# A change to a kernel

A Trainium2 kernel in Tile. Each change is traced through the code before it is run; then its result is given, and at the end why.

## The inputs

From the reference program:

~~~python
kernel_name = 'mk_macaron_d1_jaxref_r4_628b62'
_drawn_inputs = setup_inputs
def setup_inputs(seed: int=0):
    np.random.seed(seed)
    _w = jnp.asarray
    def _L0_attn_setup():
        import jax, jax.numpy as jnp
        import numpy as np
        N_HEAD = 16
        EPS = 1e-05
        ROPE_BASE = 10000.0
        key = jax.random.key(seed)
        ks = jax.random.split(key, 6)
        B, T, C = (2, 512, 256)
        s = 0.02
        return {'x': jax.random.normal(ks[0], (B, T, C), dtype=jnp.float32), 'wq': jax.random.normal(ks[1], (C, C), dtype=jnp.float32) * s, 'wk': jax.random.normal(ks[2], (C, C), dtype=jnp.float32) * s, 'wv': jax.random.normal(ks[3], (C, C), dtype=jnp.float32) * s, 'wproj': jax.random.normal(ks[4], (C, C), dtype=jnp.float32) * s, 'g_rms': jnp.ones((C // N_HEAD,), dtype=jnp.float32)}
    _L0_attn_in = _L0_attn_setup()
    def _L0_ffn_setup():
        import jax, jax.numpy as jnp
        import numpy as np
        D_MODEL = 256
        EXPERT_DIM = 1024
        N_EXPERTS = 8
        CAP_FACTOR = 0.5
        key = jax.random.key(seed)
        ks = jax.random.split(key, 7)
        inp = {'input': jax.random.normal(ks[0], (4, 1024, D_MODEL), dtype=jnp.float32), 'w_switch': jax.random.normal(ks[1], (D_MODEL, N_EXPERTS), dtype=jnp.float32) * 0.02, 'b_switch': jnp.zeros((N_EXPERTS,), jnp.float32), 'w1': jax.random.normal(ks[2], (N_EXPERTS, D_MODEL, EXPERT_DIM), dtype=jnp.float32) * 0.02, 'b1': jnp.zeros((N_EXPERTS, EXPERT_DIM), jnp.float32), 'w2': jax.random.normal(ks[3], (N_EXPERTS, EXPERT_DIM, D_MODEL), dtype=jnp.float32) * 0.02, 'b2': jnp.zeros((N_EXPERTS, D_MODEL), jnp.float32)}
        return inp
    _L0_ffn_in = _L0_ffn_setup()
    _d = {'L0_attn_x': _L0_attn_in['x'], 'L0_attn_wq': _L0_attn_in['wq'], 'L0_attn_wk': _L0_attn_in['wk'], 'L0_attn_wv': _L0_attn_in['wv'], 'L0_attn_wproj': _L0_attn_in['wproj'], 'L0_attn_g_rms': _L0_attn_in['g_rms'], 'L0_ffn_w_switch': _L0_ffn_in['w_switch'], 'L0_ffn_b_switch': _L0_ffn_in['b_switch'], 'L0_ffn_w1': _L0_ffn_in['w1'], 'L0_ffn_b1': _L0_ffn_in['b1'], 'L0_ffn_w2': _L0_ffn_in['w2'], 'L0_ffn_b2': _L0_ffn_in['b2']}
    _x0 = _d['L0_attn_x']
    _d['L0_attn_x'] = jax.random.normal(jax.random.fold_in(jax.random.key(seed), 1), (8, 1024, 256), dtype=_x0.dtype)
    del _x0
    return _d
def setup_inputs(seed=0):
    import zlib
    import numpy as np
    out = dict(_drawn_inputs(seed))
    spreads = {'L0_attn_g_rms': (1.0, 0.6),
     'L0_ffn_b_switch': (0.0, 0.1),
     'L0_ffn_b1': (0.0, 0.1),
     'L0_ffn_b2': (0.0, 0.1)}
    factors = {'L0_attn_wq': 4.119, 'L0_attn_wk': 4.151, 'L0_attn_wv': 2.873}
    for name, (base, spread) in spreads.items():
        noise = np.random.default_rng([zlib.crc32(name.encode()), seed]).standard_normal(out[name].shape)
        drawn = base * np.exp(spread * noise) if base else spread * noise
        out[name] = jnp.asarray(drawn.astype(out[name].dtype))
    for name, factor in factors.items():
        out[name] = (out[name] * factor).astype(out[name].dtype)
    return out
~~~

## The kernel

This version passes the check below. Parts that the changes do not touch are left out, as marked.

~~~python
from itertools import chain
import concourse.bass as bass
import concourse.tile as tile
from concourse import mybir
from concourse.masks import make_identity
F32 = mybir.dt.float32
F32R = mybir.dt.float32r
F16 = mybir.dt.float16
BF16 = mybir.dt.bfloat16
I32 = mybir.dt.int32
U32 = mybir.dt.uint32
AF = mybir.ActivationFunctionType
ALU = mybir.AluOpType
AX = mybir.AxisListType
PSUM = bass.MemoryType.PSUM
DRAM = bass.MemoryType.DRAM
P = 128
B = 8
T = 1024
D = 256
NTOK = B * T
NT = T // P
E = 8
HID = 1024
NJ = HID // P
CAP = NTOK // (2 * E)
NST = CAP // P
NSLOT = E * NST
EPS = 1e-5
BIG = 1.0e5
NH = 16
HD = 16
VH = HD + 1
CG = 32
NG = NH * CG // P
# ... lines 36 to 42 stand in the diff
    for _ in steps:
        pass
def staggered(gens, every):
    gens = list(gens)
    live, n = [], 0
    while gens or live:
        if gens and (n % every == 0 or not live):
            live.append(gens.pop(0))
        for g in list(live):
            try:
                next(g)
# ... lines 54 to 57 left out
class Block:
    def __init__(self, nc, tc, a, ctx):
        self.nc, self.tc, self.a = nc, tc, a
        self.cp = ctx.enter_context(tc.tile_pool(name="const", bufs=1))
        self.dp = ctx.enter_context(tc.tile_pool(name="dram", bufs=1, space=DRAM))
        self.constants()
    def constants(self):
        nc, cp, a = self.nc, self.cp, self.a
        nc.scalar.preload_act_table_set("natural_log_exp_and_others")
        self.ident = cp.tile([P, P], F32, name="ident")
        make_identity(nc, self.ident)
        self.ones = cp.tile([P, P], BF16, name="ones")
        nc.vector.memset(self.ones, 1.0)
        self.tri = cp.tile([P, P], BF16, name="tri")
        nc.vector.memset(self.tri, 1.0)
        nc.gpsimd.affine_select(
            self.tri, self.tri, pattern=[[1, P]], compare_op=ALU.is_ge,
            fill=0.0, base=0, channel_multiplier=-1,
        )
        ii = cp.tile([P, P], I32, name="ii")
        nc.gpsimd.iota(ii, pattern=[[1, P]], base=0, channel_multiplier=0)
        self.iota = cp.tile([P, P], BF16, name="iota")
        nc.vector.tensor_copy(self.iota, ii)
        self.iota32 = cp.tile([P, NSLOT], F32, name="iota32")
        nc.vector.tensor_copy(self.iota32, ii[:, :NSLOT])
        self.tidx = cp.tile([P, B * NT], F32, name="tidx")
        nc.vector.tensor_scalar(self.tidx, ii[:, : B * NT], 1.0, None, ALU.add)
        self.down = cp.tile([P, NT, E], F32, name="down")
        self.base = cp.tile([P, NT, E], F32, name="base")
# ... lines 87 to 96 left out
        self.bsw = cp.tile([P, E], F32, name="bsw")
# ... lines 98 to 115 left out
    def ln_stats(self, pool, x, n, tag, res):
        nc = self.nc
        st = pool.tile([P, n, 6], F32, tag=tag + "st", name=tag + "st")
        mv = pool.tile([P, n, 2], F32, tag=tag + "mv", name=tag + "mv")
        for i in range(n):
            nc.vector.bn_stats(st[:, i], x[:, i])
            nc.vector.bn_aggr(mv[:, i], st[:, i])
            if i % 4 == 3 and i + 1 < n:
                yield
        ve = pool.tile([P, n], F32, tag=tag + "ve", name=tag + "ve")
        nc.vector.tensor_scalar(ve, mv[:, :, 1], EPS, None, ALU.add)
        y = self.rsqrt_start(pool, ve, [P, n], tag)
        yield
        self.rsqrt_end(pool, ve, y, [P, n], tag)
        res.extend((mv, y))
    def shift(self, pool, mv, rs, n, tag):
        nb = pool.tile([P, n], F32, tag=tag + "nb", name=tag + "nb")
        self.nc.vector.scalar_tensor_tensor(nb, mv[:, :, 0], -1.0, rs, ALU.mult, ALU.mult)
        return nb
    def normalize_act(self, out, x, nb, rs, i):
        self.nc.scalar.activation(
            out, x[:, i], AF.Identity, scale=rs[:, i : i + 1], bias=nb[:, i : i + 1]
        )
    def normalize(self, out, x, mv, rs, i):
        return self.nc.vector.tensor_scalar(
            out, x[:, i], mv[:, i, 0:1], rs[:, i : i + 1], ALU.subtract, ALU.mult
        )
    def split(self, hi, lo, src, busy=False):
        if busy:
            self.nc.vector.tensor_copy(hi, src)
        else:
            self.nc.scalar.copy(hi, src)
        self.nc.vector.tensor_tensor(lo, src, hi.bitcast(F32), ALU.subtract)
    def mm3(self, out, lhs, rhs, start, stop):
        (lh, ll), (rh, rl) = lhs, rhs
        mm = self.nc.tensor.matmul
        mm(out, lh, rh, start=start, stop=False)
        mm(out, lh, rl, start=False, stop=False)
        mm(out, ll, rh, start=False, stop=stop)
    def route_begin(self, pool):
        self.runc = pool.tile([P, E], F32, name="runc")
        self.acc = pool.tile([P, 2 * NSLOT], F32, name="acc")
        self.route_reset()
# ... lines 159 to 175 stand in the diff
            for k in range(2):
                for c in range(2):
                    o = (2 * k + c) * CG
                    nc.tensor.matmul(
                        pl[o : o + CG], self.wsw[:, c], xt[:, c, k], start=True, stop=True, skip_group_check=True
# ... lines 181 to 187 stand in the diff
                    self.normalize(xn[:, k], x8, mv, rs, pair * 2 + k)
                else:
                    self.normalize_act(xn[:, k], x8, nb, rs, pair * 2 + k)
            yield
            pt = psp.tile([P, 2, 2, P], F32, tag=tags[0], name="rt")
            for k in range(2):
                for c in range(2):
                    nc.tensor.transpose(pt[:, c, k], xn[:, k, c * P : (c + 1) * P], self.ident)
            xt = pool.tile([P, 2, 2, P], F32, tag="rxT", name="rxT", bufs=2 + self.rb // 4)
            copy(xt, pt)
            yield
            if before:
                logits(*before)
# ... lines 201 to 288 stand in the diff
    def route_end(self, pool):
        nc = self.nc
        f = pool.tile([P, NSLOT], F32, tag="idxf", name="idxf")
        nc.vector.tensor_scalar(f, self.acc[:, :NSLOT], float(P), float(-P), ALU.mult, ALU.add)
        nc.vector.tensor_tensor(f, f, self.acc[:, NSLOT:], ALU.add)
        rd = pool.tile([P, NSLOT], U32, tag="rd", name="rd")
        nc.vector.tensor_scalar(rd, f, 0.0, None, ALU.max)
        nc.vector.tensor_scalar(self.acc[:, :NSLOT], self.acc[:, :NSLOT], 0.5, BIG, ALU.is_lt, ALU.mult)
        wr = pool.tile([P, NSLOT], U32, tag="wr", name="wr")
        nc.vector.tensor_tensor(f, f, self.acc[:, :NSLOT], ALU.add)
        nc.vector.tensor_copy(wr, f)
        return rd, wr
    def route_all(self, src, dst, width=4, begin=None):
        nc, tc = self.nc, self.tc
        self.rb = 2 * width
        with tc.tile_pool(name="ra", bufs=width, reuse_waits="tile") as pool, tc.tile_pool(name="rap", bufs=4, space=PSUM, reuse_waits="tile") as psp:
            def group(g):
# ... lines 306 to 312 stand in the diff
    def weights(self, e):
        nc, a, pool = self.nc, self.a, self.wx
        w1 = pool.tile([P, 2, HID], F32, tag="w1", name="w1", bufs=1)
        nc.sync.dma_start(w1, a["w1"][e].rearrange("(c p) h -> p c h", p=P))
        w2 = pool.tile([P, NJ, D], F32, tag="w2", name="w2", bufs=1)
        nc.sync.dma_start(w2, a["w2"][e].rearrange("(j p) d -> p j d", p=P))
        yield
        w1h = pool.tile([P, 2, HID], F32R, tag="w1h", name="w1h", bufs=2)
        w1l = pool.tile([P, 2, HID], F32R, tag="w1l", name="w1l", bufs=2)
        w2h = pool.tile([P, NJ, D], F32R, tag="w2h", name="w2h", bufs=2)
        w2l = pool.tile([P, NJ, D], F32R, tag="w2l", name="w2l", bufs=2)
        self.w[e] = w1h, w1l, w2h, w2l
        for c in range(2):
            for f in range(2):
                s = slice(f * HID // 2, (f + 1) * HID // 2)
                self.split(w1h[:, c, s], w1l[:, c, s], w1[:, c, s])
                yield
        for f in range(4):
            s = slice(f * NJ // 4, (f + 1) * NJ // 4)
            self.split(w2h[:, s], w2l[:, s], w2[:, s])
            yield
    def rows(self, pool, psp, src, rd, e):
        nc = self.nc
        xg = pool.tile([P, NST, D], F32, tag="xg", name="xg", bufs=2)
        for s in range(NST):
            k = e * NST + s
            ins = nc.gpsimd.indirect_dma_start(
                out=xg[:, s], out_offset=None, in_=src,
# ... lines 341 to 343 left out
            if e == 1:
                self.tc.add_manual_dep(
                    ins.ins, self.first,
                    mybir.DependencyInfo(mybir.DependencyClass.Sync, mybir.DependencyReason.DATA), reason="rows of expert 0 first",
# ... lines 348 to 350 left out
        yield from self.ln_stats(pool, xg, NST, "e", stats)
        mv, rs = stats
# ... lines 353 to 359 left out
        xh = pool.tile([P, 2, NST, P], F32R, tag="xh", name="xh", bufs=2)
        xl = pool.tile([P, 2, NST, P], F32R, tag="xl", name="xl", bufs=2)
        for c in range(2):
            pt = psp.tile([P, NST, P], F32, tag="t", name="et", bufs=1)
# ... lines 364 to 379 left out
    def experts(self, src, dst, rd, wr, begin=None):
        nc, tc = self.nc, self.tc
        with tc.tile_pool(name="ex", bufs=2, reuse_waits="tile") as pool, \
                tc.tile_pool(name="exp", bufs=2, space=PSUM, reuse_waits="tile") as psp:
# ... lines 384 to 387 left out
            def second(e, j, h, py):
                w2h, w2l = self.w[e][2:]
                hh, hl = h
                for s in range(NST):
                    ss = slice(s * P, (s + 1) * P)
# ... lines 393 to 409 left out
                if e == E - 1:
                    before, *mid, last = writes[-NST - 1 :]
                    sync = mybir.DependencyInfo(mybir.DependencyClass.Sync, mybir.DependencyReason.DATA)
                    for m, ins in enumerate(mid[1:]):
                        for o in mid[: m + 1]:
                            tc.declare_no_dep(ins, o, reason="different rows")
                        tc.add_manual_dep(ins, before.name, sync, reason="rows of the experts before")
                    for ins in mid:
                        tc.add_manual_dep(last, ins.name, sync, reason="readers wait for the last")
            for e in range(E):
                fill = iter(())
                if e + 1 < E:
                    fill = chain(self.weights(e + 1), self.rows(pool, psp, src, rd, e + 1))
                (w1h, w1l, _, _), (xh, xl, _) = self.w[e], self.x[e]
                py = [psp.tile([P, 2, D], F32, tag=f"y{z}", name=f"py{z}", bufs=2) for z in range(2)]
                for j in range(NJ):
# ... lines 426 to 436 left out
                    wait.append((e, j, (hh, hl), py))
                    if len(wait) > 2:
                        second(*wait.pop(0))
                    for _ in range(3):
                        next(fill, None)
                run(fill)
            for w in wait:
                second(*w)
    def attn_constants(self, cp):
# ... lines 446 to 453 left out
        nc.vector.tensor_tensor(same, g, gc, ALU.is_equal)
# ... lines 455 to 459 left out
        with self.tc.tile_pool(name="wload", bufs=1, reuse_waits="tile") as wp:
            self.rc, self.rs = self.rope_tables(cp, wp, gc, "f")
# ... lines 462 to 465 left out
            self.split(self.wqh, self.wql, w)
            self.split(self.wph, self.wpl, wo)
    def rope_tables(self, cp, tmp, g, tag):
        nc = self.nc
        tab = tmp.tile([P, 2, NT, HD], F32, name="tab" + tag)
        nc.sync.dma_start(tab, self.a["rope"].rearrange("s (t p) d -> p s t d", p=P))
        rc = cp.tile([P, NT, HD], F32, name="rc" + tag)
        rs = cp.tile([P, NT, HD], F32, name="rs" + tag)
        nc.vector.tensor_tensor(rc, tab[:, 0], g.unsqueeze(1).to_broadcast([P, NT, HD]), ALU.mult)
        for h in range(2):
            o = slice(h * HD // 2, (h + 1) * HD // 2)
            i = slice((1 - h) * HD // 2, (2 - h) * HD // 2)
            nc.vector.tensor_tensor(
                rs[:, :, o], tab[:, 1, :, o], g[:, i].unsqueeze(1).to_broadcast([P, NT, HD // 2]), ALU.mult
            )
# ... lines 481 to 487 stand in the diff
        vt = vtt[:, :, : NH * VH].rearrange("p t (h w) -> p t h w", w=VH)
# ... lines 489 to 511 stand in the diff
                if k == 0:
                    yield
        x4s, xT, rs = {}, {}, {}
        def front(pair):
            half, o = pair // 2, pair % 2 * 2
            if o == 0:
                x4 = pool.tile([P, 4, D], F32, tag="ax4", name="ax4", bufs=1)
                t0 = b * T + half * 4 * P
                nc.sync.dma_start(x4, src[t0 : t0 + 4 * P, :].rearrange("(t p) d -> p t d", p=P))
# ... lines 521 to 531 stand in the diff
            yield
            pt = psw.tile([P, 2, 2, P], F32, tag="w", name="apt")
            for k in range(2):
                for c in range(2):
                    nc.tensor.transpose(pt[:, c, k], xn[:, k, c * P : (c + 1) * P], self.ident)
# ... lines 537 to 543 stand in the diff
            xh, xl = xT.pop(pair)
            ss = pool.tile([P, 2, 32], F32, tag="ss", name="ss")
            rots = []
            for k in range(2):
                i = pair * 2 + k
                pqk = psw.tile([P, 512], F32, tag="w", name="pqk")
                for c in range(2):
                    self.mm3(pqk, (xh[:, c, k], xl[:, c, k]),
                             (self.wqh[:, c, :512], self.wql[:, c, :512]), c == 0, c == 1)
                yield
# ... lines 554 to 556 left out
                rot = pool.tile([P, 32, HD], F32, tag="rot", name="rot", bufs=2)
                nc.vector.tensor_tensor(
                    rot, pqk.rearrange("p (h d) -> p h d", d=HD),
                    self.rc[:, i].unsqueeze(1).to_broadcast([P, 32, HD]), ALU.mult,
                )
                sw = pool.tile([P, 32, 2, HD // 2], F32, tag="sw", name="sw", bufs=1)
                nc.vector.tensor_tensor(
                    sw, u[:, :, ::-1],
                    self.rs[:, i].rearrange("p (two d) -> p two d", two=2).unsqueeze(1).to_broadcast([P, 32, 2, 8]),
                    ALU.mult,
                )
                pv = psw.tile([P, D], F32, tag="w", name="pv")
                for c in range(2):
                    self.mm3(pv, (xh[:, c, k], xl[:, c, k]),
                             (self.wqh[:, c, 512:], self.wql[:, c, 512:]), c == 0, c == 1)
                yield
                nc.vector.tensor_tensor(rot, rot, sw.rearrange("p h two d -> p h (two d)"), ALU.add)
                nc.vector.tensor_reduce(
# ... lines 575 to 589 stand in the diff
        ps = [pss.tile([P, 512], F32, tag="s", name="ps") for _ in range(2)]
        for k in range(2):
            r = slice(k * 64, k * 64 + 64)
            nc.tensor.matmul(
                ps[k], qkT[r, 8 + q, kt * P : (kt + 1) * P], qkT[r, q, n * 512 : (n + 1) * 512],
                start=True, stop=True,
            )
        for k in range(2):
            nc.scalar.activation(p[:, k], ps[k], AF.Exp, scale=0.25 / (QS * QS))
        return p
    def products(self, pv, b, g, kt, ps):
        vt = self.qkv[b][1]
        for j in range(GH):
            h = g * GH + j
            self.nc.tensor.matmul(
# ... lines 605 to 637 stand in the diff
            nc.sync.dma_start(xr, src[t0 : t0 + 2 * P, :].rearrange("(t p) d -> p t d", p=P))
            pt = psw.tile([P, 2, 2, P], F32, tag="w", name="ypt")
            for k in range(2):
                for c in range(2):
                    nc.tensor.transpose(
                        pt[:, c, k], x8[:, pair * 2 + k, c * P : (c + 1) * P], self.ident
                    )
            yield
            yh = pool.tile([P, 2, 2, P], F32R, tag="axh", name="yh", bufs=2)
            yl = pool.tile([P, 2, 2, P], F32R, tag="axl", name="yl", bufs=2)
            self.split(yh, yl, pt, busy)
            yield
            po = psw.tile([P, 2, D], F32, tag="w", name="po")
# ... lines 651 to 706 stand in the diff
        nc = self.nc
        fb = pool.tile([P, 1], BF16, name="flagb")
        nc.vector.tensor_scalar(fb, self.fine, -1.0, 1.0, ALU.mult, ALU.add)
        fi = pool.tile([1, 1], I32, name="flagi")
        with self.pool("flp", space=PSUM) as psp:
            ps = psp.tile([1, 1], F32, name="flagp")
            nc.tensor.matmul(ps, fb, self.ones[:, :1], start=True, stop=True)
            nc.vector.tensor_copy(fi, ps)
        return nc.values_load(fi[:, :], min_val=0, max_val=P)
    def attn_general(self, src, dst):
        nc, tc = self.nc, self.tc
        with tc.For_i(0, NTOK, T) as t0:
            with tc.tile_pool(name="gt", bufs=2) as pool, tc.tile_pool(name="gk", bufs=1) as keep, \
                    tc.tile_pool(name="gs", bufs=2, space=PSUM) as pss, \
                    tc.tile_pool(name="gw", bufs=4, space=PSUM) as psw:
                rct, rst = self.rope_tables(keep, keep, self.g, "g")
                x8 = keep.tile([P, NT, D], F32, name="gx8")
                nc.sync.dma_start(x8, src[bass.ds(t0, T), :].rearrange("(t p) d -> p t d", p=P))
                stats = []
                run(self.ln_stats(keep, x8, NT, "g", stats))
                mv, rs = stats
                qk = keep.tile([P, NT, 32, HD], F32, name="gqk")
                v = keep.tile([P, NT, D], F32, name="gv")
                for i in range(NT):
                    xn = pool.tile([P, D], F32, tag="gxn", name="gxn")
                    nc.vector.tensor_scalar(
                        xn, x8[:, i], mv[:, i, 0:1], rs[:, i : i + 1], ALU.subtract, ALU.mult
                    )
                    pt = psw.tile([P, 2, P], F32, tag="w", name="gpt")
                    for c in range(2):
                        nc.tensor.transpose(pt[:, c], xn[:, c * P : (c + 1) * P], self.ident)
                    xh = pool.tile([P, 2, P], F32R, tag="gxh", name="gxh")
                    xl = pool.tile([P, 2, P], F32R, tag="gxl", name="gxl")
                    self.split(xh, xl, pt)
                    pqk = psw.tile([P, 32, HD], F32, tag="w", name="gpqk")
                    pv = psw.tile([P, D], F32, tag="w", name="gpv")
                    for c in range(2):
                        self.mm3(pqk.rearrange("p h d -> p (h d)"), (xh[:, c], xl[:, c]),
# ... lines 745 to 751 left out
                    ss = pool.tile([P, 32], F32, tag="gss", name="gss")
# ... lines 753 to 768 left out
                y8 = keep.tile([P, NT, D], F32, name="gy8")
                for h in range(NH):
                    qT = pool.tile([HD, 2, T], F32, tag="gqT", name="gqT")
                    for z in range(2):
                        for f in range(2):
                            pt = psw.tile([HD, 4, P], F32, tag="w", name="gqt")
# ... lines 775 to 777 left out
                    for i in range(NT):
                        ps = pss.tile([P, T], F32, tag="s", name="gps")
# ... lines 780 to 789 left out
                        nc.scalar.activation(
                            p, ps, AF.Exp, bias=nm, scale=0.25 / (QS * QS), accum_out=den
                        )
                        pT = pool.tile([P, NT, P], F32, tag="gpT", name="gpT")
                        for f in range(2):
                            pt = psw.tile([P, 4, P], F32, tag="w", name="gpp")
                            for k in range(4):
                                nc.tensor.transpose(pt[:, k], p[:, (f * 4 + k) * P : (f * 4 + k + 1) * P], self.ident)
                            nc.scalar.copy(pT[:, f * 4 : f * 4 + 4], pt)
                        py = psw.tile([P, HD], F32, tag="w", name="gpy")
# ... lines 800 to 803 left out
                        nc.vector.reciprocal(den, den)
                        nc.vector.tensor_scalar(y8[:, i, h * HD : (h + 1) * HD], py, den, None, ALU.mult)
                for i in range(NT):
                    pt = psw.tile([P, 2, P], F32, tag="w", name="gyt")
                    for c in range(2):
                        nc.tensor.transpose(pt[:, c], y8[:, i, c * P : (c + 1) * P], self.ident)
                    yh = pool.tile([P, 2, P], F32R, tag="gxh", name="gyh")
                    yl = pool.tile([P, 2, P], F32R, tag="gxl", name="gyl")
                    self.split(yh, yl, pt)
                    po = psw.tile([P, D], F32, tag="w", name="gpo")
                    for c in range(2):
                        self.mm3(po, (yh[:, c], yl[:, c]), (self.wph[:, c], self.wpl[:, c]), c == 0, c == 1)
                    nc.vector.tensor_tensor(x8[:, i], po, x8[:, i], ALU.add)
                nc.sync.dma_start(dst[bass.ds(t0, T), :].rearrange("(t p) d -> p t d", p=P), x8)
    def pool(self, name, bufs=1, **kw):
        return self.tc.tile_pool(name=name, bufs=bufs, reuse_waits="tile", **kw)
    def whole(self):
        a = self.a
        x1 = self.dp.tile([NTOK, D], F32, name="x1")
        x2 = self.dp.tile([NTOK, D], F32, name="x2")
        with self.pool("ac") as ac, self.pool("ix") as ix:
            self.route_begin(ix)
            with self.pool("wx") as wx:
                self.route_all(a["x"], x1, begin=lambda: self.experts_begin(wx))
                self.experts(a["x"], x1, *self.route_end(ix), lambda: self.attn_constants(ac))
            self.route_reset()
            with self.pool("ay") as ay:
# ... lines 831 to 837 stand in the diff
            with self.tc.If(bad > 0):
                self.attn_general(x1, x2)
                self.route_reset()
                with self.pool("wx") as wx:
                    self.route_all(x2, a["out"], 2, begin=lambda: self.experts_begin(wx))
                    self.experts(x2, a["out"], *self.route_end(ix))
def kernel(**inputs):
    from contextlib import ExitStack
    import ml_dtypes
    import numpy as np
    import concourse.bacc as bacc
    from concourse.bass_utils import run_bass_kernel_spmd
# ... lines 850 to 852 left out
    angle = np.outer(np.arange(T, dtype=f32), freq)
    cos = np.cos(angle).astype(ml_dtypes.bfloat16).astype(f32)
    sin = np.sin(angle).astype(ml_dtypes.bfloat16).astype(f32)
    host = {
        "x": x["x"].reshape(NTOK, D),
        "wqkvT": np.concatenate([x["wq"].T, x["wk"].T, x["wv"].T], axis=1),
        "wprojT": x["wproj"].T,
# ... lines 860 to 864 left out
        "b1T": x["b1"].reshape(E * HID // P, P).T,
# ... lines 866 to 870 left out
    for name, v in host.items():
        arrays[f"in_{name}"] = v = np.ascontiguousarray(v)
        a[name] = nc.dram_tensor(f"in_{name}", v.shape, mybir.dt.from_np(v.dtype), kind="ExternalInput").ap()
# ... lines 874 to 879 left out
~~~

## The check

Each version is built for the chip and then run in the instruction-level simulator with its race detector on. The run must end, and the outputs must be finite and agree with the reference within bounds. A version can fail by a data race, a semaphore race, a deadlock, NaN or inf, wrong values, a read of memory that it has not written, or a refusal by the build. The simulator fills memory that was never written with NaN and refuses most reads of bytes that still belong to an earlier tile. Tile gives a tile its slot at its first write; tiles of one tag take their slots in the order in which the code first writes them, while other ready work may be reordered; a deadlock over slots is found when the kernel is built. The race detector takes semaphore waits and drains, with what follows from them, as order. Queue order serves between TensorE's matmuls and transposes, except in the row-tile case below; on another engine it does not order a compute instruction's write after an earlier compute instruction's read, whatever the distance. It also counts as data races, when nothing orders them, two engines on one PSUM bank and 32-partition quadrant, reads included; two matmuls from different row tiles of one tiling mode into one bank and quadrant; and two Pool instructions in which different Q7 cores both read or both write the same 16 partitions, the cores being counted from each operand's start partition. A wait on an engine's compute instruction covers its earlier compute instructions. Most reads of SBUF or PSUM bytes last written under another tensor's name are refused, padding included.

## Change 1, to the kernel above

~~~diff
--- before.py
+++ after.py
@@ -36,7 +36,12 @@
 GH = NH // NG
 QS = 64.0
 G_MAX = 4.0
-FILL = 85
+PREP = 48
+PREP_HALF = 30
+OUT = 6
+ROUTE = 24
+GAP = 8
+LATE = 10
 STAG = 6
 LAG = 2
 def run(steps):
@@ -159,17 +164,17 @@
     def route_reset(self):
         self.nc.vector.memset(self.runc, 0.0)
         self.nc.vector.memset(self.acc, 0.0)
-    def route_group(self, pool, psp, tags, g, x8, xd, dst, busy=False):
-        nc = self.nc
+    def route_group(self, pool, psp, tags, t0, x8, xd, dst, busy=False):
+        nc, nt = self.nc, x8.shape[1]
         res = []
-        yield from self.ln_stats(pool, x8, NT, "r", res)
+        yield from self.ln_stats(pool, x8, nt, "r", res)
         mv, rs = res
-        nb = self.shift(pool, mv, rs, NT, "r")
-        sc = pool.tile([P, 2, NT], F32, tag="rsc", name="rsc")
+        nb = self.shift(pool, mv, rs, nt, "r")
+        sc = pool.tile([P, 2, nt], F32, tag="rsc", name="rsc")
         nc.vector.tensor_scalar(sc[:, 0], rs, 0.5, 1.0, ALU.mult, ALU.add)
         nc.vector.tensor_scalar(sc[:, 1], nb, 0.5, None, ALU.mult)
         yield
-        lT = pool.tile([P, NT // 2, P], F32, tag="lT", name="lT", bufs=self.rb // 2)
+        lT = pool.tile([P, nt // 2, P], F32, tag="lT", name="lT", bufs=self.rb // 2)
         copy = nc.vector.tensor_copy if busy else nc.scalar.copy
         def logits(pair, xt):
             pl = psp.tile([P, P], F32, tag=tags[1], name="rl")
@@ -181,7 +186,7 @@
                     )
             copy(lT[:, pair], pl)
         before = None
-        for pair in range(NT // 2):
+        for pair in range(nt // 2):
             xn = pool.tile([P, 2, D], F32, tag="axn", name="rxn", bufs=self.rb)
             for k in range(2):
                 if busy:
@@ -201,88 +206,88 @@
             before = pair, xt
         yield
         logits(*before)
-        for i in range(NT):
+        for i in range(nt):
             eng = nc.vector if busy else nc.gpsimd
             eng.tensor_scalar(xd[:, i], x8[:, i], sc[:, 0, i : i + 1], sc[:, 1, i : i + 1], ALU.mult, ALU.add)
             if i % 2 == 1:
                 yield
-        nc.sync.dma_start(dst[g * T : (g + 1) * T, :].rearrange("(t p) d -> p t d", p=P), xd)
-        plt = psp.tile([P, NT // 2, P], F32, tag=tags[0], name="rlt")
-        for pair in range(NT // 2):
+        nc.sync.dma_start(dst[t0 * P : (t0 + nt) * P, :].rearrange("(t p) d -> p t d", p=P), xd)
+        plt = psp.tile([P, nt // 2, P], F32, tag=tags[0], name="rlt")
+        for pair in range(nt // 2):
             nc.tensor.transpose(plt[:, pair], lT[:, pair], self.ident)
         yield
-        lg = pool.tile([P, NT, E], F32, tag="lg", name="lg")
+        lg = pool.tile([P, nt, E], F32, tag="lg", name="lg")
         nc.vector.tensor_reduce(
             lg.rearrange("p (t k) e -> p t k e", k=2),
             plt.rearrange("p t (k c e) -> p t k e c", k=2, c=2)[:, :, :, :E], AX.X, ALU.add,
         )
-        nc.vector.tensor_tensor(lg, lg, self.bsw.unsqueeze(1).to_broadcast([P, NT, E]), ALU.add)
-        mx = pool.tile([P, NT], F32, tag="mx", name="mx")
+        nc.vector.tensor_tensor(lg, lg, self.bsw.unsqueeze(1).to_broadcast([P, nt, E]), ALU.add)
+        mx = pool.tile([P, nt], F32, tag="mx", name="mx")
         nc.vector.tensor_reduce(mx, lg, AX.X, ALU.max)
-        cand = pool.tile([P, NT, E], F32, tag="cand", name="cand")
-        nc.vector.tensor_tensor(cand, lg, mx.unsqueeze(2).to_broadcast([P, NT, E]), ALU.is_equal)
-        nc.vector.tensor_tensor(cand, cand, self.down, ALU.mult)
-        mc = pool.tile([P, NT], F32, tag="mc", name="mc")
+        cand = pool.tile([P, nt, E], F32, tag="cand", name="cand")
+        nc.vector.tensor_tensor(cand, lg, mx.unsqueeze(2).to_broadcast([P, nt, E]), ALU.is_equal)
+        nc.vector.tensor_tensor(cand, cand, self.down[:, :nt], ALU.mult)
+        mc = pool.tile([P, nt], F32, tag="mc", name="mc")
         nc.vector.tensor_reduce(mc, cand, AX.X, ALU.max)
-        oh = pool.tile([P, NT, E], BF16, tag="oh", name="oh")
-        nc.vector.tensor_tensor(oh, cand, mc.unsqueeze(2).to_broadcast([P, NT, E]), ALU.is_equal)
+        oh = pool.tile([P, nt, E], BF16, tag="oh", name="oh")
+        nc.vector.tensor_tensor(oh, cand, mc.unsqueeze(2).to_broadcast([P, nt, E]), ALU.is_equal)
         yield
         if busy:
             yield
         pp = psp.tile([P, 512], F32, tag=tags[1], name="rp")
-        ppv = pp[:, : NT * E].rearrange("p (t e) -> p t e", e=E)
+        ppv = pp[:, : nt * E].rearrange("p (t e) -> p t e", e=E)
         nc.tensor.matmul(ppv, self.tri, oh, start=True, stop=False, skip_group_check=True)
-        for j in range(NT - 1):
+        for j in range(nt - 1):
             nc.tensor.matmul(
                 ppv[:, j + 1 :], self.ones,
-                oh[:, j : j + 1].to_broadcast([P, NT - 1 - j, E]),
-                start=False, stop=(j == NT - 2), skip_group_check=True,
+                oh[:, j : j + 1].to_broadcast([P, nt - 1 - j, E]),
+                start=False, stop=(j == nt - 2), skip_group_check=True,
             )
-        pq = pp[:, NT * E : NT * E + E]
-        for j in range(NT):
+        pq = pp[:, nt * E : nt * E + E]
+        for j in range(nt):
             nc.tensor.matmul(
-                pq, self.ones, oh[:, j], start=False, stop=(j == NT - 1), skip_group_check=True
+                pq, self.ones, oh[:, j], start=False, stop=(j == nt - 1), skip_group_check=True
             )
         yield
-        pos = pool.tile([P, NT, E], F32, tag="pos", name="pos")
-        nc.vector.tensor_tensor(pos, ppv, self.runc.unsqueeze(1).to_broadcast([P, NT, E]), ALU.add)
+        pos = pool.tile([P, nt, E], F32, tag="pos", name="pos")
+        nc.vector.tensor_tensor(pos, ppv, self.runc.unsqueeze(1).to_broadcast([P, nt, E]), ALU.add)
         nc.vector.tensor_tensor(self.runc, pq, self.runc, ALU.add)
-        over = pool.tile([P, NT, E], F32, tag="over", name="over")
+        over = pool.tile([P, nt, E], F32, tag="over", name="over")
         nc.vector.tensor_scalar(over, pos, float(CAP), BIG, ALU.is_gt, ALU.mult)
-        nc.vector.tensor_tensor(pos, pos, self.base, ALU.add)
+        nc.vector.tensor_tensor(pos, pos, self.base[:, :nt], ALU.add)
         nc.vector.tensor_tensor(pos, pos, over, ALU.add)
         nc.vector.tensor_tensor(pos, pos, oh, ALU.mult)
-        sl = pool.tile([P, NT], I32, tag="sl", name="sl")
+        sl = pool.tile([P, nt], I32, tag="sl", name="sl")
         with nc.allow_low_precision(reason="sums of one integer and zeros"):
             nc.vector.tensor_reduce(sl, pos, AX.X, ALU.add)
-        s2 = pool.tile([P, 2, NT], I32, tag="s2", name="s2")
+        s2 = pool.tile([P, 2, nt], I32, tag="s2", name="s2")
         nc.vector.tensor_scalar(s2[:, 0], sl, 7, None, ALU.logical_shift_right)
         nc.vector.tensor_scalar(s2[:, 1], sl, P - 1, None, ALU.bitwise_and)
-        sf = pool.tile([P, 2, NT], F32, tag="sf", name="sf")
+        sf = pool.tile([P, 2, nt], F32, tag="sf", name="sf")
         nc.vector.tensor_copy(sf, s2)
         yield
-        hi = pool.tile([P, NT, NSLOT], F32, tag="hi", name="hi", bufs=min(2, self.rb // 2))
+        hi = pool.tile([P, nt, NSLOT], F32, tag="hi", name="hi", bufs=min(2, self.rb // 2))
         nc.vector.tensor_tensor(
-            hi, self.iota32.unsqueeze(1).to_broadcast([P, NT, NSLOT]),
-            sf[:, 0].unsqueeze(2).to_broadcast([P, NT, NSLOT]), ALU.is_equal,
+            hi, self.iota32.unsqueeze(1).to_broadcast([P, nt, NSLOT]),
+            sf[:, 0].unsqueeze(2).to_broadcast([P, nt, NSLOT]), ALU.is_equal,
         )
-        r = pool.tile([P, NT, 2, NSLOT], BF16, tag="rr", name="rr", bufs=min(2, self.rb // 2))
+        r = pool.tile([P, nt, 2, NSLOT], BF16, tag="rr", name="rr", bufs=min(2, self.rb // 2))
         nc.vector.tensor_tensor(
             r[:, :, 0], hi,
-            self.tidx[:, g * NT : (g + 1) * NT].unsqueeze(2).to_broadcast([P, NT, NSLOT]), ALU.mult,
+            self.tidx[:, t0 : t0 + nt].unsqueeze(2).to_broadcast([P, nt, NSLOT]), ALU.mult,
         )
         nc.vector.tensor_scalar(r[:, :, 1], hi, self.pidx, None, ALU.mult)
-        lo = pool.tile([P, NT, P], BF16, tag="lo", name="lo", bufs=min(2, self.rb // 2))
-        for i in range(NT):
+        lo = pool.tile([P, nt, P], BF16, tag="lo", name="lo", bufs=min(2, self.rb // 2))
+        for i in range(nt):
             nc.vector.tensor_scalar(lo[:, i], self.iota, sf[:, 1, i : i + 1], None, ALU.is_equal)
         yield
         if busy:
             yield
             yield
         pa = psp.tile([P, 2 * NSLOT], F32, tag=tags[1], name="ra")
-        for i in range(NT):
+        for i in range(nt):
             nc.tensor.matmul(
-                pa, lo[:, i], r[:, i].rearrange("p a b -> p (a b)"), start=(i == 0), stop=(i == NT - 1)
+                pa, lo[:, i], r[:, i].rearrange("p a b -> p (a b)"), start=(i == 0), stop=(i == nt - 1)
             )
         yield
         nc.vector.tensor_tensor(self.acc, pa, self.acc, ALU.add)
@@ -306,7 +311,7 @@
                 x8 = pool.tile([P, NT, D], F32, tag="x8", name="x8", bufs=width + 2)
                 nc.sync.dma_start(x8, src[g * T : (g + 1) * T, :].rearrange("(t p) d -> p t d", p=P))
                 yield
-                yield from self.route_group(pool, psp, ("t", "l"), g, x8, x8, dst)
+                yield from self.route_group(pool, psp, ("t", "l"), g * NT, x8, x8, dst)
             for n in staggered([group(g) for g in range(B)], STAG):
                 if n == 8 and begin:
                     begin()
@@ -481,7 +486,7 @@
         nc.vector.tensor_scalar(rc, rc, QS, None, ALU.mult)
         nc.vector.tensor_scalar(rs, rs, QS, None, ALU.mult)
         return rc, rs
-    def attn_prep(self, pool, psw, b, src, busy=True):
+    def attn_prep(self, pool, psw, b, src, first):
         nc = self.nc
         qkT = pool.tile([P, 16, T], F16, tag="qkT", name="qkT", bufs=2)
         vtt = pool.tile([P, NT, NH * VH + CG - VH], F32, tag="vt", name="vt", bufs=2)
@@ -489,23 +494,24 @@
         nc.gpsimd.memset(vt[:, :, :, HD], 1.0)
         nc.gpsimd.memset(vtt[:, :, NH * VH :], 0.0)
         self.qkv[b] = qkT, vtt
-        copy = nc.vector.tensor_copy if busy else nc.scalar.copy
-        def tail(i0, rots, ss):
+        def copy(pair, out, x):
+            (nc.scalar.copy if pair < first else nc.vector.tensor_copy)(out, x)
+        def tail(pair, rots, ss):
             nc.vector.tensor_scalar(ss, ss, 1.0 / HD, EPS, ALU.mult, ALU.add)
             rq = self.rsqrt_start(pool, ss, [P, 2, 32], "q")
             yield
             self.rsqrt_end(pool, ss, rq, [P, 2, 32], "q")
             for k in range(2):
-                i = i0 + k
+                i = pair * 2 + k
                 rot = rots[k]
                 nc.vector.tensor_tensor(rot, rot, rq[:, k].unsqueeze(2).to_broadcast([P, 32, HD]), ALU.mult)
                 st = pool.tile([P, 32, 4, HD], F16, tag="stk", name="stk", bufs=2)
-                copy(st[:, :, 0], rot)
+                copy(pair, st[:, :, 0], rot)
                 nc.vector.tensor_tensor(st[:, :, 1], rot, st[:, :, 0], ALU.subtract)
                 yield
                 nc.vector.tensor_copy(st[:, :NH, 2], st[:, :NH, 1])
                 nc.vector.tensor_copy(st[:, :NH, 3], st[:, :NH, 0])
-                copy(st[:, NH:, 2:], st[:, NH:, :2])
+                copy(pair, st[:, NH:, 2:], st[:, NH:, :2])
                 nc.sync.dma_start_transpose(
                     qkT[:, :, i * P : (i + 1) * P], st.rearrange("p h s d -> p (h s d)")
                 )
@@ -521,11 +527,11 @@
                 yield
                 res = []
                 yield from self.ln_stats(pool, x4, 4, "a", res)
-                x4s[half] = x4, *res, None if busy else self.shift(pool, *res, 4, "a")
+                x4s[half] = x4, *res, self.shift(pool, *res, 4, "a") if pair < first else None
             x4, mv, rstd, nb = x4s[half]
             xn = pool.tile([P, 2, D], F32, tag="axn", name="axn", bufs=2)
             for k in range(2):
-                if busy:
+                if pair >= first:
                     self.normalize(xn[:, k], x4, mv, rstd, o + k)
                 else:
                     self.normalize_act(xn[:, k], x4, nb, rstd, o + k)
@@ -537,7 +543,7 @@
             yield
             xh = pool.tile([P, 2, 2, P], F32R, tag="axh", name="axh", bufs=2)
             xl = pool.tile([P, 2, 2, P], F32R, tag="axl", name="axl", bufs=2)
-            self.split(xh, xl, pt, busy)
+            self.split(xh, xl, pt, pair >= first)
             xT[pair] = xh, xl
             yield
         def mid(pair):
@@ -575,15 +581,15 @@
                     ss[:, k], sq.rearrange("p (h d) -> p h d", d=HD), AX.X, ALU.add
                 )
                 rots.append(rot)
-                copy(vt[:, i, :, :HD], pv.rearrange("p (h d) -> p h d", d=HD))
+                copy(pair, vt[:, i, :, :HD], pv.rearrange("p (h d) -> p h d", d=HD))
             rs[pair] = rots, ss
         yield from front(0)
         for pair in range(NT // 2):
             yield from mid(pair)
             if pair + 1 < NT // 2:
                 yield from front(pair + 1)
-            yield from tail(pair * 2, *rs.pop(pair))
-    def scores(self, pool, pss, b, g, kt, j, n):
+            yield from tail(pair, *rs.pop(pair))
+    def scores(self, pool, pss, b, g, n, kt, j):
         nc = self.nc
         qkT, q = self.qkv[b][0], g * GH // 2 + j
         p = pool.tile([P, 2, 512], F32, tag="p", name="p", bufs=8)
@@ -605,33 +611,32 @@
                 pv[j * CG : (j + 1) * CG], vt[:, kt, h * VH : h * VH + CG], ps[j // 2][:, j % 2],
                 start=(kt == 0), stop=(kt == NT - 1), skip_group_check=True,
             )
-    def group_end(self, pool, psw, b, g, pvs):
-        nc = self.nc
-        if g == 0:
+    def group_end(self, pool, psw, b, g, n, pv):
+        nc = self.nc
+        if g == n == 0:
             self.y8[b] = self.ay.tile([P, NT, NH, HD], F32, tag="y8", name="y8", bufs=2)
         y8 = self.y8[b]
-        for n, pv in enumerate(pvs):
-            yT = pool.tile([P, 512], F32, tag="yT", name="yT", bufs=2)
-            nc.vector.tensor_copy(yT, pv)
-            yield
-            pt = psw.tile([P, 4, GH, CG], F32, tag="w", name="gpt")
-            for k in range(4):
-                nc.tensor.transpose(
-                    pt[:, k].rearrange("p j c -> p (j c)"), yT[:, k * P : (k + 1) * P], self.ident
-                )
-            yield
-            rec = pool.tile([P, 4, GH], F32, tag="rec", name="rec")
-            nc.vector.reciprocal(rec, pt[:, :, :, HD])
-            nc.vector.tensor_tensor(
-                y8[:, n * 4 : n * 4 + 4, g * GH : (g + 1) * GH], pt[:, :, :, :HD],
-                rec.unsqueeze(3).to_broadcast([P, 4, GH, HD]), ALU.mult,
+        yT = pool.tile([P, 512], F32, tag="yT", name="yT", bufs=2)
+        nc.vector.tensor_copy(yT, pv)
+        yield
+        pt = psw.tile([P, 4, GH, CG], F32, tag="w", name="gpt")
+        for k in range(4):
+            nc.tensor.transpose(
+                pt[:, k].rearrange("p j c -> p (j c)"), yT[:, k * P : (k + 1) * P], self.ident
             )
-            yield
-    def attn_out(self, pool, psw, b, src, dst, route, busy=True):
+        yield
+        rec = pool.tile([P, 4, GH], F32, tag="rec", name="rec")
+        nc.vector.reciprocal(rec, pt[:, :, :, HD])
+        nc.vector.tensor_tensor(
+            y8[:, n * 4 : n * 4 + 4, g * GH : (g + 1) * GH], pt[:, :, :, :HD],
+            rec.unsqueeze(3).to_broadcast([P, 4, GH, HD]), ALU.mult,
+        )
+        yield
+    def attn_out(self, pool, psw, b, n, src, dst, route, busy=True):
         nc = self.nc
         y8 = self.y8[b]
         x8 = y8.rearrange("p t h d -> p t (h d)")
-        for pair in range(NT // 2):
+        for pair in range(n * NT // 4, (n + 1) * NT // 4):
             ts = slice(pair * 2, pair * 2 + 2)
             t0 = b * T + pair * 2 * P
             xr = pool.tile([P, 2, D], F32, tag="xr", name="xr", bufs=2)
@@ -651,56 +656,77 @@
             for k in range(2):
                 for c in range(2):
                     (lh, ll), (rh, rl) = (yh[:, c, k], yl[:, c, k]), (self.wph[:, c], self.wpl[:, c])
-                    for n, (l, r) in enumerate(((lh, rh), (lh, rl), (ll, rh))):
-                        nc.tensor.matmul(po[:, k], l, r, start=(k == 0 and c == 0 and n == 0),
-                                         stop=(c == 1 and n == 2), skip_group_check=True)
+                    for m, (l, r) in enumerate(((lh, rh), (lh, rl), (ll, rh))):
+                        nc.tensor.matmul(po[:, k], l, r, start=(k == 0 and c == 0 and m == 0),
+                                         stop=(c == 1 and m == 2), skip_group_check=True)
             yield
             nc.vector.tensor_tensor(x8[:, ts], po, xr, ALU.add)
-        nc.sync.dma_start(dst[b * T : (b + 1) * T, :].rearrange("(t p) d -> p t d", p=P), x8)
-        yield from self.route_group(pool, psw, ("w", "w"), b, x8, x8, route, busy)
+        ts = slice(n * NT // 2, (n + 1) * NT // 2)
+        rows = slice((b * NT + ts.start) * P, (b * NT + ts.stop) * P)
+        nc.sync.dma_start(dst[rows, :].rearrange("(t p) d -> p t d", p=P), x8[:, ts])
+        if b == B - 1:
+            yield from self.route_group(pool, psw, ("w", "w"), b * NT + ts.start, x8[:, ts], x8[:, ts], route, busy)
+        elif n == 1:
+            yield from self.route_group(pool, psw, ("w", "w"), b * NT, x8, x8, route, busy)
     def attention(self, src, dst, route, ay):
         tc = self.tc
         self.rb = 2
         with tc.tile_pool(name="at", bufs=2, reuse_waits="tile") as pool, \
                 tc.tile_pool(name="as", bufs=4, space=PSUM, reuse_waits="tile") as pss, \
-                tc.tile_pool(name="av", bufs=1, space=PSUM, reuse_waits="tile") as psv, \
+                tc.tile_pool(name="av", bufs=2, space=PSUM, reuse_waits="tile") as psv, \
                 tc.tile_pool(name="aw", bufs=2, space=PSUM, reuse_waits="tile") as psw:
             self.qkv, self.y8, self.ay = {}, {}, ay
-            run(self.attn_prep(pool, psw, 0, src, False))
-            outs = [self.attn_out(pool, psw, b, src, dst, route) for b in range(B - 1)]
-            steps = [(b, g, kt) for b in range(B) for g in range(NG) for kt in range(NT)]
+            prep = self.attn_prep(pool, psw, 0, src, 2)
+            for _ in range(PREP_HALF):
+                next(prep)
+            steps = []
+            for b in range(B):
+                for n in range(2):
+                    for g in range(0, NG, 2):
+                        jobs = [(b, g, n), (b, g + 1, n)]
+                        if b == n == g == 0:
+                            steps += [(*j, k + i) for k in (0, NT // 2) for j in jobs for i in range(NT // 2)]
+                        else:
+                            steps += [(*j, k) for j in jobs for k in range(NT)]
+            per = 4 * NG * NT
+            fills = [(prep, PREP - PREP_HALF, 0, 2 * NT)]
+            for b in range(B):
+                t = b * per
+                if b + 1 < B:
+                    fills.append((self.attn_prep(pool, psw, b + 1, src, 0), PREP, t + (2 * NT if b == 0 else 0), t + per - GAP))
+                for n in range(2):
+                    if b + n < B:
+                        u = t + (n + 1) * per // 2 + LATE
+                        k = OUT + (ROUTE if n or b == B - 1 else 0)
+                        fills.append((self.attn_out(pool, psw, b, n, src, dst, route), k, u, u + per // 2 - LATE - GAP))
             with tc.manual_schedule(engines={mybir.EngineType.PE}):
-                self.pipeline(pool, pss, psv, psw, src, steps, outs)
-    def pipeline(self, pool, pss, psv, psw, src, steps, outs):
-        n, per = len(steps), NG * NT * GH
-        ps = {}
-        fill, ends, used = iter(()), [], 0
-        for s in range(n * GH + LAG):
-            m, b = s % per, s // per
-            i, j = divmod(s, GH)
-            if i < n:
-                if m == LAG + 2:
-                    fill = chain(*([outs[b - 1]] if b else []),
-                                 *([self.attn_prep(pool, psw, b + 1, src)] if (b + 1) * per < n * GH else []))
-                    used = 0
-                if m == 0:
-                    run(fill)
-                ps[s] = self.scores(pool, pss, *steps[i], j % 2, j // 2)
-            i, k = divmod(s - LAG, GH)
-            if i >= 0:
-                if steps[i][2] == k == 0:
-                    pv = [psv.tile([P, 512], F32, tag=f"pv{z}", name=f"pv{z}") for z in range(2)]
-                if k % 2:
-                    self.products(pv[k // 2], *steps[i], [ps.pop(s - LAG - 1), ps.pop(s - LAG)])
-                if k == GH - 1:
-                    if steps[i][2] == NT - 1:
-                        ends.append(self.group_end(pool, psw, *steps[i][:2], pv))
+                self.pipeline(pool, pss, psv, psw, steps, fills)
+    def pipeline(self, pool, pss, psv, psw, steps, fills):
+        ps, pv, ends = {}, {}, []
+        done = [0] * len(fills)
+        for s in range(2 * len(steps) + LAG):
+            if s < 2 * len(steps):
+                for i, (gen, k, t0, t1) in enumerate(fills):
+                    if s >= t1 and done[i] >= 0:
+                        run(gen)
+                        done[i] = -1
+                ps[s] = self.scores(pool, pss, *steps[s // 2], s % 2)
+            if s >= LAG and s % 2:
+                b, g, n, kt = steps[(s - LAG) // 2]
+                if kt == 0:
+                    pv[g] = psv.tile([P, 512], F32, tag="pv", name="pv")
+                self.products(pv[g], b, g, kt, [ps.pop(s - LAG - 1), ps.pop(s - LAG)])
+                if kt == NT - 1:
+                    ends.append(self.group_end(pool, psw, b, g, n, pv.pop(g)))
             if ends and next(ends[0], ends) is ends:
                 ends.pop(0)
-            want = FILL * (m - LAG - 2) // (per - 4 * GH - LAG - 2)
-            while used < want and m >= LAG + 2 and m % 2 == 0:
-                next(fill, None)
-                used += 1
+            if s % 2 == 0:
+                for i, (gen, k, t0, t1) in enumerate(fills):
+                    if t0 <= s < t1:
+                        want = -(-k * (s + 2 - t0) // (t1 - t0))
+                        while 0 <= done[i] < want:
+                            next(gen, None)
+                            done[i] += 1
         for e in ends:
             run(e)
     def bad_flag(self, pool):
@@ -831,7 +857,7 @@
                 self.attention(x1, x2, a["out"], ay)
                 with self.pool("wx") as wx:
                     with self.pool("ao", 2) as ao, self.pool("aop", 4, space=PSUM) as aop:
-                        run(self.attn_out(ao, aop, B - 1, x1, x2, a["out"], False))
+                        run(self.attn_out(ao, aop, B - 1, 1, x1, x2, a["out"], False))
                         self.experts_begin(wx)
                     self.experts(x2, a["out"], *self.route_end(ix))
             bad = self.bad_flag(ac)
~~~

### Trace

1. The hunks, in order.
- Constants: FILL goes; PREP=48, PREP_HALF=30, OUT=6, ROUTE=24, GAP=8 and LATE=10 come.
- `route_group`: takes tile index `t0` and `nt = x8.shape[1]`; every NT in shapes, `down`, `base`, `tidx` and dst rows becomes nt.
- `route_all`: passes `g * NT`.
- `attn_prep`: `first` replaces `busy`, so the engine is chosen per pair.
- `scores`: argument order becomes b, g, n, kt, j.
- `group_end`: handles one half n and one pv.
- `attn_out`: one half of a batch; routes halves of batch 7 separately.
- `attention` and `pipeline`: psv becomes one tag "pv" with 2 bufs; new step order; fills in time windows, several at once.
- `whole`: the tail call handles half 1 of batch 7.

2. Step list. NT=8, NG=4, GH=4, so a batch has 2·2·2·8 = 64 steps, 128 values of s, and `per = 4 * NG * NT` = 128. Each step is (b, g, n, kt), which matches `scores(..., b, g, n, kt, j)` with j = s % 2. Products run at odd s: s=3 takes steps[0] with ps[0] and ps[1]; s=1025 takes step 511. Each p is popped once, at most three scores behind, within 8 bufs. In `products`, `ps[j // 2][:, j % 2]` is head g·4+j, and scores uses q = 2g+j, so heads agree.

3. Is batch 0 ready when its scores start after only 30 nexts? Printed yields: front is 5 for a new half, 3 otherwise; mid 4; tail 4. Total 5+3+5+3+16+16 = 48 = PREP. The first 29 are front0 5, mid0 4, front1 3, tail0 4, mid1 4, front2 5, tail1 4. The 30th next finishes tail1 with the transpose of tile 3, then issues the first pqk of mid2. So qkT columns 0..511 and vt rows 0..3 are written. Steps 0..7 use n=0 and kt 0..3 for g=0 and g=1. Step 8 (s=16) first needs kt=4, and there `s >= t1` with t1 = 2·NT = 16 runs the rest before `scores`. `next(prep)` cannot meet StopIteration at 30. Hidden lines 554-556 might hold a yield, but the printed count already equals 48. The reads stay behind the writes.

4. Accumulators. g=0 and g=1 of batch 0 interleave with two pv tiles, in two banks. `start=(kt == 0)` clears only that bank and, for each j, its own 32-partition quadrant; the Trainium skill (PSUM page) states the zero region so. Returning to g=0 at kt=4 therefore adds to intact bits. g=0 ends at step 11 (s=25) and its yT copy is traced in that same s; g=1 ends at s=33; g=2 first writes at s=35. Both slots are by then due for release through DVE copies. PSUM totals 4+2+2 = 8 banks.

5. Does `attn_out` read y8 too early? Half 0 of batch b has its last product at s=t+65; group_end's three nexts fall at 65, 66 and 67. The fill starts at t+64+10 = t+74. Half 1 ends at t+131 and starts at t+138. The first writer makes the tile on `g == n == 0`, the first group of each batch. Tile orders the data besides.

6. Order of routes, since `runc` runs over tokens. Half 1 of batch b runs in t+138..t+184, and half 0 of batch b+1 in t+202..t+248. Batch 6 finishes by 952; batch 7 half 0 runs 970..1016, below 1024, so `run(gen)` fires. Half 1 follows after the pipeline in `whole`. Token order is kept, and lT with one buf never has two routes open.

7. Routing with nt=4. t0 = 56 or 60; tidx has 64 columns; dst rows are t0·128 onwards. pp uses columns 0..31 for ppv and 32..39 for pq; the tri matmul has start=True and clears the bank's bits, so pq's first matmul overwrites. The j loop makes 3 matmuls, the last with stop. `lg.rearrange("p (t k) e ...")` has 2·2 tiles against plt with 2 pairs. Slots of a shared tag take the largest shape and each tile is written before being read. In-place xd on `x8[:, ts]` for half 0 leaves tiles 4..7 to group_end. The earlier store of `x8[:, ts]` to x2 is an accessor Tile orders before the overwrite.

8. `attn_out` renames its inner counter to m, so n survives to `ts` and the `elif n == 1`. Pairs are 0,1 or 2,3. The store for n=0 happens in its own generator for every batch.

9. `attn_prep` with first=2: at pair 0 `shift` is made and kept in x4s[0], used by pairs 0 and 1; pair 2 stores None and takes `normalize`. With first=0 all go to `normalize`. `copy(pair, out, x)` is given three arguments at each call.

10. Slots with concurrent fills. Tag axh has 2 bufs, shared by prep's xh and out's yh. Prep traces mid(p) before the split of front(p+1), so it holds one; out holds one from split to po. A new tile therefore always finds a slot whose PE readers were traced earlier. The sequence xh, yh1, yh2 needs yh1's slot rather than the oldest; allocation is from a free pool, so it gets it. axn: one for prep, one for the route, 2 bufs.

11. Tag w has 2 bufs, and now prep, out and group_end may each hold one tile over a yield. With PE order fixed, can a third stall for ever? It waits for a DVE or ACT consumer of an earlier w tile. Those consumers write, among others, rot, sw, vt, yh, xh, y8, x8, lg, pos or acc; their slots are released by DVE, ACT, DMA, or PE instructions traced before (step 10). DVE and ACT are not under `manual_schedule`. No cycle appears.

12. The vt memset. For b≥1 the prep of b+1 starts at s=t, and its Pool memset takes the vt slot of b-1, whose last products are traced at s=t+1. The memset waits for that release; no PE instruction up to t+1 depends on the new vt, and the first write of prep data into vt comes after more than six yields. Only Pool is delayed. qkT's first write is later still, after b-1's scores ended at t-1. y8[b] needs y8[b-2], finished at t-72.

13. The rest of the space does not grow: ao's tiles shrink, psv stays at two banks, "anb" existed for batch 0. FILL has no printed use left. `chain` is still used in `experts`.

14. Nothing found fails. The riskiest new access is the vt memset traced before the old tile's last read, closed by the release that depends on all accessors, with the w interleaving next to it. Forecast: the version should pass; the remaining doubt is a slot deadlock at build.

Verdict before the run: it passes the check (chance of passing: 80 in 100).

### Result

The version passed the check.

## Why change 1 passed

A near version read memory that it had not written, or went out of bounds:

~~~text
RuntimeError: Attempt to read data for sbuf tensor qkT_4082 (id: 631) accessed memory that's potentially conflicting with
  - w1h_3219 (line 325, 
~~~

From that version to this one:

~~~diff
--- before.py
+++ after.py
@@ -38,5 +38,5 @@
 G_MAX = 4.0
 PREP = 48
-PREP_HALF = 24
+PREP_HALF = 30
 OUT = 6
 ROUTE = 24
@@ -709,5 +709,5 @@
                 for i, (gen, k, t0, t1) in enumerate(fills):
                     if s >= t1 and done[i] >= 0:
-                        nn=sum(1 for _ in gen); print('CNT',i,k,done[i],nn)
+                        run(gen)
                         done[i] = -1
                 ps[s] = self.scores(pool, pss, *steps[s // 2], s % 2)
~~~

The change is most exposed where batch 0's scores start before its prep has finished. `scores` at n=0 reads `qkT[r, q, n * 512 : (n + 1) * 512]`, columns 0 to 511, so the transposes of tiles 0 to 3 must already be in program order. Tile can only make a read wait for writes traced before it; the printed code does not show that rule, but the near run agrees with it.

The order is front0 5 yields, mid0 4, front1 3, tail0 4, mid1 4, front2 5, tail1 4: 29. Tail1's last yield stands before the k=1 transpose, so next number 30 issues tile 3. `PREP_HALF = 30` is exactly enough. Key tiles 4 to 7 are first read at s=16, where `if s >= t1 and done[i] >= 0:` runs the rest first.

With 24, prep stops inside front2, at its fourth yield, and tail1 has not begun. Columns 256 to 511 have no write, and the score at s=0 is traced before any fill. The message shows a read of `qkT_4082` meeting bytes left by `w1h_3219`; it does not print the reading instruction, so the s=0 score matmul is likely. The other differing line, a counting print in place of `run(gen)`, drains the generator too and is not the cause.

On a chip. No chip run of this version is shown, and a pass in the simulator leaves that open.

The trace in hindsight. Step 3 decided it: it counted 29 yields, put the transpose of tile 3 in next number 30, and closed the kt=4 read at s=16. The recount agrees, and the near version fails where that count falls short. Step 14 ranked the vt memset as riskiest, while the near run points to step 3's margin. Step 3's yield total rested partly on left-out lines in `mid`, matched against `PREP`. Steps 10 and 11 leaned on how slots are picked from the free pool and on releases not followed one by one; the pass settles that no slot deadlock was found at build.

To carry over. When a generator is advanced a fixed number of times before its consumer is traced, count its yields up to the last write the first read needs, remembering that code after a yield runs only on the following next.
